# A change to a kernel

A Trainium2 kernel in raw Bass. Each change is traced through the code before it is run; then its result is given, and at the end why.

## The inputs

The reference program's inputs, by name, type and shape:

~~~text
x: float32 [16, 224, 512]
ctx_768: float32 [16, 750, 384]
L0_xattn_Wq: float32 [512, 512]
L0_xattn_bq: float32 [512]
L0_xattn_Wk: float32 [512, 384]
L0_xattn_bk: float32 [512]
L0_xattn_Wv: float32 [512, 384]
L0_xattn_bv: float32 [512]
L0_xattn_Wo: float32 [512, 512]
L0_xattn_bo: float32 [512]
L0_ffn_w1: float32 [8, 512, 256]
L0_ffn_b1: float32 [8, 256]
L0_ffn_w2: float32 [8, 256, 512]
L0_ffn_b2: float32 [8, 512]
L0_ffn_centroids: float32 [8, 512]
L0_ffn_w_route: float32 [8, 512]
~~~

## The kernel

This version passes the check below. Parts that the changes do not touch are left out, as marked.

~~~python
from contextlib import ExitStack
import concourse.bass as bass
from concourse import mybir
F32 = mybir.dt.float32
F32R = mybir.dt.float32r
ALU = mybir.AluOpType
ACT = mybir.ActivationFunctionType
AX = mybir.AxisListType
P = 128
B, NQ, D = 16, 224, 512
NKV, C = 750, 384
H, HD = 16, 32
SCALE = 1.0 / float(HD) ** 0.5
EPS = 1e-5
DC, CC = D // P, C // P
QT, QP = 2, NQ // 2
KT, KP = 6, NKV // 6
# ... lines 18 to 23 left out
I32 = mybir.dt.int32
RSQRT_SEED = float(0x5F3759DF)
RSQRT_STEPS = 12
SCRATCH = {}
def rsqrt(dve, done, before, src, eps, guard, v, y, tmp, first=0, last=RSQRT_STEPS):
# ... lines 29 to 31 left out
    for _ in range(3):
# ... lines 33 to 42 left out
def wait_all(eng, *waits):
    counts = [n if isinstance(n, int) else eng.snap(eng.to_reg(n)) for _, n in waits]
    for (semaphore, _), n in zip(waits, counts):
# ... lines 46 to 52 left out
PROLOGUE = (["xT0", "xT1"] + [k + s for s in ("_0", "_1") for k in ("K0", "K1", "Q")]
# ... lines 54 to 59 left out
        if kind[0] in "xV" or (t >= 2 and kind in ("K0", "K1", "Q")) or (t == 3 and kind == "mT"):
            return False
    return True
def unit_table():
# ... lines 64 to 68 left out
    base = {"prologue": 0, "first": len(PROLOGUE)}
# ... lines 70 to 81 left out
def attention_phase(nc, x, ctxT, wqT, bq, wkT, bk, wvT, bv, woT, bo, ident, x1):
    with ExitStack() as es:
        def sb(name, shape, dt=F32):
            return es.enter_context(nc.sbuf_tensor(name, shape, dt))
        def sem(name):
            return es.enter_context(nc.semaphore(name))
# ... lines 88 to 94 left out
        ones = sb("ones", [P, HD])
# ... lines 96 to 108 left out
        psum_p = sb("psum_p", [P, GH, NQ])
        mx, mneg = sb("mx", [P, 2 * GH]), sb("mneg", [2 * GH, QP], F32R)
        o_s, rec = sb("o_s", [P, NQ]), sb("rec", [P, NQ])
        oT_h, oT_l = sb("oT_h", [P, NG, NQ], F32R), sb("oT_l", [P, NG, NQ], F32R)
        S = es.enter_context(nc.psum_tensor("S", [P, 3, 512], F32))
        X = es.enter_context(nc.psum_tensor("X", [P, 2, 512], F32))
        O = es.enter_context(nc.psum_tensor("O", [P, 512], F32))
        M = es.enter_context(nc.psum_tensor("M", [P, 2, 512], F32))
        w_in = [sem(f"w_in_{n}") for n in "kqvo"]
        c_in = sem("c_in")
        cleared = sem("cleared")
        w_hi, w_lo = sem("w_hi"), sem("w_lo")
# ... lines 121 to 133 left out
        m_in = sem("m_in")
        x_full, max_done = sem("x_full"), sem("max_done")
        s_full, exp_done = sem("s_full"), sem("exp_done")
        pv_done = sem("pv_done")
        sum_step = sem("sum_step")
# ... lines 139 to 145 stand in the diff
        raw_k = pr[:].rearrange("p a b c n -> p (a b c n)")[:, 0:CC * D]
        raw_q = pr[:].rearrange("p a b c n -> p (a b c n)")[:, CC * D:CC * D + DC * D]
        raw_v = v01[:].rearrange("p a n -> p (a n)")
        raw_o = v23[:].rearrange("p a b n -> p (a b n)")[:, 0:DC * D]
        def v_of(t, par):
# ... lines 151 to 153 left out
        def batches(eng, one):
            one(0, "first", 0)
            with eng.Fori(0, (B - 2) // 2) as pair:
                one(pair * 2 + 1, "mid", 1)
                one(pair * 2 + 2, "mid", 0)
            one(B - 1, "last", 1)
        def has(part, t, kind):
            return (t, kind) in PARTS[part]
        def wait_full(eng, part, b, t, kind):
            bank, count = misc(part, b, t, kind)
            eng.wait_ge(misc_full[bank], count + 1)
            return bank
        def wait_freed(eng, part, b, t, *kinds):
            for semaphore, count in freed(part, b, t, *kinds):
                eng.wait_ge(semaphore, count)
        def freed(part, b, t, *kinds):
            last = dict(misc(part, b, t, kind) for kind in kinds)
            return [(misc_free[bank], count + 1) for bank, count in last.items()]
# ... lines 172 to 175 left out
        with nc.Block() as block:
            @block.sync
            def _(sp):
                def load_w(n, dst, src):
                    sp.dma_start(dst.rearrange("p (c n) -> p c n", n=D),
                                 src.rearrange("(c p) n -> p c n", p=P)).then_inc(w_in[n], 16)
# ... lines 182 to 185 left out
                def stack_q(t):
                    for row, src in ((0, qh_s), (HD, qh_s), (2 * HD, ql_s)):
                        sp.dma_start(qst[row:row + HD, GH * t:GH * (t + 1), :].bitcast(F32),
                                     src[:, :].bitcast(F32)).then_inc(qst_in, 16)
                def stack_k(t):
                    for row, src in ((0, kh_s), (2 * HD, kh_s), (HD, kl_s)):
                        sp.dma_start(kst[row:row + HD, GH * t:GH * (t + 1), :].bitcast(F32),
                                     src[:, :].bitcast(F32)).then_inc(kst_in, 16)
# ... lines 194 to 200 left out
                for dst, src in ((id_s[:, :], ident), (bk_s[:, :], bk), (bq_s[:, :], bq), (bv_s[:, :], bv),
                                 (bo_s[:, :], bo.partition_broadcast(P))):
                    sp.dma_start(dst, src).then_inc(c_in, 16)
# ... lines 204 to 250 left out
                sp.wait_ge(x1_out, 32 * (B - 1))
                load_x(B - 1)
                wait_freed(sp, "epilogue", 0, 0, "O0", "O1")
                sp.dma_start(x1v[B - 1], xb[0:QP, :, :]).then_inc(x1_out, 16)
                sp.dma_start(accv[B - 1], xb[0:QP, :, :]).then_inc(x1_out, 16)
                sp.wait_ge(x1_out, 32 * B)
            @block.gpsimd
            def _(pool):
                def ctx_lo_part(b, c):
                    pool.wait_ge(ctx_hi, CC * b + c + 1)
                    pool.tensor_tensor(out=ctx_l[:, c, :], in0=ctx_r[:, c % 2, :], in1=ctx_h[:, c, :],
                                       op=ALU.subtract).then_inc(ctx_lo, 1)
                def add_chunk(g, p, buf):
                    pool.wait_ge(exp_done, 12 * g + 4 * p + 4)
                    tiles = [pr[0:KP, buf, :, i, :] for i in range(2)]
                    if p == 0:
                        pool.tensor_tensor(out=psum_p[0:KP, :, :], in0=tiles[0], in1=tiles[1],
                                           op=ALU.add).then_inc(sum_step, 1)
                        return
                    for i in range(2):
                        pool.wait_ge(sum_step, 5 * g + 2 * p - 1 + i)
                        pool.tensor_tensor(out=psum_p[0:KP, :, :], in0=psum_p[0:KP, :, :], in1=tiles[i],
                                           op=ALU.add).then_inc(sum_step, 1)
                def add_bo():
                    for qt in range(QT):
                        pool.tensor_tensor(out=xb[0:QP, qt, :], in0=xb[0:QP, qt, :], in1=bo_s[0:QP, :],
                                           op=ALU.add).then_inc(bo_added, 1)
# ... lines 278 to 301 left out
                pool.wait_ge(x_in, 16 * 2 * B)
                add_bo()
            @block.scalar
            def _(act):
                def w_split(dst, raw, scale, n):
                    act.wait_ge(w_in[n], 16)
                    act.activation(dst[:, :, :], raw.rearrange("p (c n) -> p c n", n=D), ACT.Copy,
                                   scale=scale).then_inc(w_hi, 1)
# ... lines 310 to 317 left out
                def k_hi(part, b, t, kind, g, tg, i):
                    off, w = KHALF[i]
                    bank = wait_full(act, part, b, t, kind)
                    act.activation(kh_s[:, off:off + w], M[:, bank, 0:w], ACT.Identity,
                                   bias=bk_s[:, tg:tg + 1]).then_inc(kh_done, 1)
                def q_hi(part, b, t, kind, g, tg):
                    bank = wait_full(act, part, b, t, kind)
                    act.activation(qh_s[:, :], M[:, bank, 0:NQ], ACT.Identity,
                                   bias=bq_s[:, tg:tg + 1]).then_inc(qh_done, 1)
                def max_out(part, b, t):
                    bank, _ = misc(part, b, t, "mT")
# ... lines 329 to 444 left out
            def _(dve):
# ... lines 446 to 470 left out
                def xT_rest(part, b, t, i, n):
                    bank, _ = misc(part, b, t, f"xT{i}")
# ... lines 473 to 477 left out
                def k_lo(part, b, t, kind, g, tg, i):
                    off, w = KHALF[i]
                    bank, _ = misc(part, b, t, kind)
# ... lines 481 to 484 left out
                def q_lo(part, b, t, kind, g, tg):
                    bank, _ = misc(part, b, t, kind)
# ... lines 487 to 515 left out
                def normalise(part, b, t, g):
                    bank, count = misc(part, b, t, "den")
# ... lines 518 to 600 left out
            def _(pe):
                def claim(part, b, t, kind):
                    bank, count = misc(part, b, t, kind)
# ... lines 604 to 648 left out
                def transpose_max(part, b, t, g):
                    bank, full = claim(part, b, t, "mT")
                    pe.wait_ge(max_done, 8 * (g + 1))
                    pe.transpose(M[0:2 * GH, bank, 0:QP], mx[0:QP, :], id_s[0:QP, 0:QP]).then_inc(full, 1)
# ... lines 653 to 656 left out
                pe.wait_ge(w_lo, 1)
                for g in range(2):
                    project_k("prologue", 0, 0, f"K0_{g}", g, 0)
                    project_k("prologue", 0, 0, f"K1_{g}", g, 1)
                    if g == 0:
                        pe.wait_ge(w_lo, 2)
# ... lines 663 to 665 left out
                pe.wait_ge(w_lo, 3)
# ... lines 667 to 672 left out
                pe.wait_ge(w_lo, 4)
# ... lines 674 to 782 left out
                values(4 * B - 1, NG - 1, 1, 2)
                denominators("epilogue", 0, 0, 4 * B - 1)
                for qt in range(QT):
                    project_o("epilogue", 0, 0, qt, B)
E, DE = 8, 256
FT = E * DE // P
TB = 512
NM = TB // P
# ... lines 791 to 804 stand in the diff
            return es.enter_context(nc.sbuf_tensor(name, shape, dt))
# ... lines 806 to 812 stand in the diff
        b1_th, b1_tl = sb("b1_th", [2 * E, P], F32R), sb("b1_tl", [2 * E, P], F32R)
        rows = sb("rows", [P, 2, NM, ROW])
        xTf = sb("xTf", [P, DC, TB])
        stage = sb("stage", [P, 2, 2 * D])
        id_s = sb("id2_s", [P, P])
# ... lines 818 to 825 stand in the diff
        vrec, settled = sb("bvrec", [P, NM]), sb("bsettled", [P, 1])
# ... lines 827 to 841 stand in the diff
        hTs = sb("hTs", [P, 2, 2, 2, P], F32R)
# ... lines 843 to 851 stand in the diff
        Y = es.enter_context(nc.psum_tensor("Y", [P, 2, 512], F32))
        fold = [Y[:, 0, :], Y[:, 1, :], M[:, 0, :], M[:, 1, :]]
        c_in, b1_in, b2_in = sem("c_in"), sem("b1_in"), sem("b2_in")
        made, cleared, masks = sem("made"), sem("ecleared"), sem("masks")
        b1_full, b1_hi, b1_lo, b1_both = sem("b1_full"), sem("b1_hi"), sem("b1_lo"), sem("b1_both")
        dump_out = sem("dump_out")
        cent_ss, newton_c, cent_done = sem("cent_ss"), sem("newton_c"), sem("cent_done")
        rw_full, rw_done = sem("rw_full"), sem("rw_done")
        w_in = [sem("ew_in0"), sem("ew_in1")]
        w_hi, w_lo = sem("ew_hi"), sem("ew_lo")
# ... lines 862 to 866 left out
        route, gap_exp = sem("route"), sem("gap_exp")
        place, sums_full = sem("place"), sem("sums_full")
        hot, hot_used = sem("hot"), sem("hot_used")
        table_done, which_done = sem("table_done"), sem("which_done")
        g_in = [sem(f"g_in{n}") for n in range(XG)]
        gate_read = sem("gate_read")
        t_full, xh_done, xl_done = sem("t_full"), sem("xh_done"), sem("xl_done")
# ... lines 874 to 880 stand in the diff
        pieces = []
        for e in range(E):
            for i, (w, hi, lo, n) in enumerate(((w1, w1_h, w1_l, DE), (w2, w2_h, w2_l, D))):
                raw = stage[:, i, :].rearrange("p (c n) -> p c n", n=n)
                pieces.append((w[e].rearrange("(c p) n -> p c n", p=P), hi[:, e], lo[:, e], raw))
        with nc.Block() as block:
            @block.sync
# ... lines 888 to 909 stand in the diff
                sp.dma_start(b1_hl[1:2, :, :].bitcast(F32), b1_tl[:, :].bitcast(F32)).then_inc(b1_both, 16)
# ... lines 911 to 925 stand in the diff
            @block.gpsimd
            def _(pool):
                pool.memset(xg[:, 0, :], 0.0).then_inc(cleared, 1)
                pool.memset(b1_hl[:, :, :].bitcast(F32), 0.0).then_inc(cleared, 1)
                pool.memset(ones[:, :], 1.0).then_inc(made, 1)
                pool.memset(ones_r[:, :].bitcast(F32), 1.0).then_inc(made, 1)
                pool.iota(iota[:, :], [[1, P]], base=0, channel_multiplier=0,
                          allow_small_or_imprecise_dtypes=True).then_inc(made, 1)
                pool.iota(lane[:, :], [[1, 1]], base=DUMP + 1, channel_multiplier=1,
# ... lines 935 to 946 stand in the diff
                        pool.wait_ge(gate_read, i - XG + 1)
                    pool.indirect_dma_start(out=xg[:, i % XG, :], out_offset=None, in_=xn_d[:, :],
                                            in_offset=bass.IndirectOffsetOnAxis(ap=table_i[:, i:i + 1], axis=0)
# ... lines 950 to 969 stand in the diff
                    _, hi, _, raw = pieces[n]
# ... lines 971 to 977 stand in the diff
                act.activation(rw[:, :, :], HT[:, 0, 0:2 * E * DC].rearrange("p (c e) -> p c e", e=2 * E),
                               ACT.Copy).then_inc(rw_done, 1)
                for k in range(NB):
                    for c in range(DC):
                        act.wait_ge(fold_full, DC * k + c + 1)
                        if c == 0 and k:
                            act.wait_ge(lg_full, k)
                        act.activation(xTf[:, c, :], fold[c], ACT.Copy).then_inc(fold_out, 1)
                    w_part(2 * k)
                    act.wait_ge(route, ROUTE_STEPS * k + GAP_STEP)
                    act.activation(gap[:, :], gap[:, :], ACT.Exp).then_inc(gap_exp, 1)
                    w_part(2 * k + 1)
                for n in range(2 * NB, W_PIECES):
                    w_part(n)
                def x_high(i):
# ... lines 993 to 995 left out
                    act.activation(xTs[:, 0, i % 2, :, :], M[:, i % 2, :].rearrange("p (c n) -> p c n", n=P),
# ... lines 997 to 1002 left out
                def h_high(i):
                    act.wait_ge(ht_full, i + 1)
                    if i >= 2:
                        act.wait_ge(y_full, i - 1)
                    act.activation(hTs[:, 0, i % 2, :, :], HT[:, i % 2, 0:DE].rearrange("p (c n) -> p c n", n=P),
                                   ACT.Copy).then_inc(hh_done, 1)
# ... lines 1009 to 1017 stand in the diff
                x_high(1)
                gelu(0)
                h_high(0)
                for i in range(TILES):
                    if i + 2 < TILES:
                        x_high(i + 2)
                    if i + 1 < TILES:
                        gelu(i + 1)
                        h_high(i + 1)
                    y_scale(i)
            @block.vector
# ... lines 1029 to 1035 stand in the diff
                rsqrt(dve, newton_c, 0, css[:, :], NORM_EPS2, ALU.max, cve[:, :], cinv[:, :], ctmp[:, :])
                dve.tensor_scalar(rc[0:E, :], rc[0:E, :], cinv[:, 0:1], None, ALU.mult).then_inc(cent_done, 1)
                dve.wait_ge(b1_hi, 1)
                dve.tensor_tensor(out=b1_tl[:, :], in0=HT[0:2 * E, 1, 0:P], in1=b1_th[:, :],
                                  op=ALU.subtract).then_inc(b1_lo, 1)
                def normalise(k):
                    x = rows[:, k % 2, :, :]
                    r = rs[:, k % 2, :]
                    n = LN_STEPS * k
                    dve.wait_ge(x_in[k % 2], 16 * (k // 2 + 1))
                    for m in range(NM):
                        dve.bn_stats(stats[:, m, :], x[:, m, 0:D]).then_inc(ln_stat, 1)
# ... lines 1048 to 1052 left out
                    dve.tensor_scalar(ve[:, 0:NM], mv[:, :, 1], EPS, None, ALU.add).then_inc(newton, 1)
                    dve.wait_ge(newton, n + 1)
                    dve.reciprocal(vrec[:, :], ve[:, 0:NM]).then_inc(newton, 1)
                    dve.wait_ge(newton, n + 2)
                    dve.scalar_tensor_tensor(out=ve[:, NM:2 * NM], in0=mv[:, :, 1], scalar=float(D), in1=vrec[:, :],
                                             op0=ALU.mult, op1=ALU.mult).then_inc(newton, 1)
# ... lines 1059 to 1061 left out
                    dve.tensor_scalar(r.bitcast(I32), ve[:, :].bitcast(I32), 1, None,
                                      ALU.logical_shift_right).then_inc(newton, 1)
                    dve.wait_ge(newton, n + 5)
                    dve.tensor_scalar(r.bitcast(I32), r.bitcast(I32), -1.0, RSQRT_SEED, ALU.mult,
                                      ALU.add).then_inc(newton, 1)
                    for i in range(3):
                        dve.wait_ge(newton, n + 6 + 3 * i)
                        dve.tensor_tensor(out=rtmp[:, :], in0=r, in1=r, op=ALU.mult).then_inc(newton, 1)
                        dve.wait_ge(newton, n + 7 + 3 * i)
                        dve.scalar_tensor_tensor(out=rtmp[:, :], in0=rtmp[:, :], scalar=-0.5, in1=ve[:, :],
                                                 op0=ALU.mult, op1=ALU.mult).then_inc(newton, 1)
                        dve.wait_ge(newton, n + 8 + 3 * i)
                        dve.scalar_tensor_tensor(out=r, in0=rtmp[:, :], scalar=1.5, in1=r, op0=ALU.add,
                                                 op1=ALU.mult).then_inc(newton, 1)
                    dve.wait_ge(newton, n + LN_STEPS)
                    for m in range(NM):
                        dve.tensor_scalar(x[:, m, 0:D], x[:, m, 0:D], mv[:, m, 0:1], r[:, m:m + 1], ALU.subtract,
                                          ALU.mult).then_inc(xn_done, 1)
                def choose(k):
                    n = ROUTE_STEPS * k
# ... lines 1082 to 1088 stand in the diff
                    dve.wait_ge(route, n + 1)
                    dve.tensor_tensor(out=logit[:, :, :], in0=logit[:, :, :], in1=lg[:, :, E:2 * E],
                                      op=ALU.add).then_inc(route, 1)
                    dve.wait_ge(route, n + 2)
                    dve.tensor_copy(settled[:, :], id_s[:, 0:1])
                    for m in range(NM):
                        dve.max(top8[:, m, :], logit[:, m, :]).then_inc(route, 1)
                    dve.wait_ge(route, n + 6)
                    dve.tensor_tensor(out=gap[:, :], in0=top8[:, :, 1], in1=top8[:, :, 0],
                                      op=ALU.subtract).then_inc(route, 1)
                    dve.tensor_tensor(out=cand[:, :, :], in0=logit[:, :, :], in1=over_e(top8[:, :, 0:1]),
                                      op=ALU.is_equal).then_inc(route, 1)
                    dve.wait_ge(route, n + 8)
                    dve.tensor_tensor(out=cand[:, :, :], in0=cand[:, :, :], in1=first_of[:, :, :],
                                      op=ALU.mult).then_inc(route, 1)
                    dve.wait_ge(route, n + 9)
                    dve.tensor_reduce(best[:, :], cand[:, :, :], AX.X, ALU.max).then_inc(route, 1)
                    dve.wait_ge(route, n + 10)
                    dve.tensor_tensor(out=p1, in0=cand[:, :, :], in1=over_e(best[:, :].unsqueeze(2)),
                                      op=ALU.is_equal).then_inc(route, 1)
                    dve.wait_ge(route, n + 11)
                    dve.tensor_tensor(out=cand[:, :, :], in0=logit[:, :, :], in1=over_e(top8[:, :, 1:2]),
                                      op=ALU.is_ge).then_inc(route, 1)
                    dve.wait_ge(route, n + 12)
                    dve.tensor_tensor(out=cand[:, :, :], in0=cand[:, :, :], in1=p1, op=ALU.subtract).then_inc(route, 1)
                    dve.wait_ge(route, n + 13)
                    dve.tensor_tensor(out=cand[:, :, :], in0=cand[:, :, :], in1=first_of[:, :, :],
                                      op=ALU.mult).then_inc(route, 1)
                    dve.wait_ge(route, n + 14)
                    dve.tensor_reduce(best[:, :], cand[:, :, :], AX.X, ALU.max).then_inc(route, 1)
# ... lines 1119 to 1138 stand in the diff
                for k in range(NB):
                    if k + 1 < NB:
# ... lines 1141 to 1194 stand in the diff
                        dve.wait_ge(hot_used, j - HOTS + 1)
                    dve.tensor_scalar(hot_row[:, j % HOTS, :], iota[:, :], low[:, j:j + 1], None,
                                      ALU.is_equal).then_inc(hot, 1)
# ... lines 1198 to 1206 stand in the diff
                    dve.wait_ge(xh_done, i + 1)
                    dve.tensor_tensor(out=xTs[:, 1, i % 2, :, :], in0=M[:, i % 2, :].rearrange("p (c n) -> p c n", n=P),
                                      in1=xTs[:, 0, i % 2, :, :], op=ALU.subtract).then_inc(xl_done, 1)
                def h_low(i):
                    dve.wait_ge(hh_done, i + 1)
                    dve.tensor_tensor(out=hTs[:, 1, i % 2, :, :],
                                      in0=HT[:, i % 2, 0:DE].rearrange("p (c n) -> p c n", n=P),
                                      in1=hTs[:, 0, i % 2, :, :], op=ALU.subtract).then_inc(hl_done, 1)
                def expert_of(i):
                    return dve.value_load(which_i[0:1, i:i + 1], min_val=0, max_val=E - 1)
                def gate_column(i, e):
                    dve.wait_ge(g_in[i % XG], 16 * (i // XG + 1))
                    if i >= 4:
                        dve.wait_ge(y_done, i - 3)
                    dve.tensor_copy(gate_c[:, i % 4:i % 4 + 1], xg[:, i % XG, bass.ds(e + D, 1)]).then_inc(gate_read, 1)
                def y_bias(i, e):
# ... lines 1223 to 1225 left out
                    dve.tensor_tensor(out=y_raw[:, i % 2, :], in0=Y[:, i % 2, :], in1=b2_all[:, e, :],
                                      op=ALU.add).then_inc(y_read, 1)
                dve.wait_ge(which_done, 1)
# ... lines 1229 to 1234 left out
                for i in range(TILES):
                    if i + 2 < TILES:
                        x_low(i + 2)
                    y_bias(i, e)
                    if i + 1 < TILES:
# ... lines 1240 to 1243 left out
            def _(pe):
                pe.wait_ge(c_in, 16 * 4)
                pe.transpose(HT[0:2 * E, 1, 0:P], b1_s[:, :], id_s[:, :]).then_inc(b1_full, 1)
                pe.wait_ge(cent_done, 1)
                for c in range(DC):
                    last = pe.transpose(HT[:, 0, 2 * E * c:2 * E * (c + 1)], rc[:, P * c:P * (c + 1)], id_s[0:2 * E, 0:2 * E])
                last.then_inc(rw_full, 1)
                pe.wait_ge(rw_done, 1)
                for k in range(NB):
                    pe.wait_ge(xn_done, NM * (k + 1))
                    for c in range(DC):
                        if k:
                            pe.wait_ge(fold_out, DC * (k - 1) + c + 1)
# ... lines 1257 to 1260 left out
                    pe.wait_ge(fold_out, DC * (k + 1))
                    if k >= 2:
                        pe.wait_ge(route, ROUTE_STEPS * (k - 2) + 2)
                    for m in range(NM):
                        for c in range(DC):
                            last = pe.matmul(HP[:, k % 2, 2 * E * m:2 * E * (m + 1)], xTf[:, c, P * m:P * (m + 1)],
                                             rw[:, c, :], start=c == 0, stop=c == DC - 1)
# ... lines 1268 to 1276 stand in the diff
                    pe.wait_ge(hot, 2 * (j + 1))
                    pe.matmul(HT[:, 0, 0:SLOTS], hot_row[:, j % HOTS, :], hot_col[:, j % HOTS, :], start=j == 0,
                              stop=j == 2 * NT - 1).then_inc(hot_used, 1)
                def fold_x(i):
                    pe.wait_ge(g_in[i % XG], 16 * (i // XG + 1))
                    if i >= 2:
                        pe.wait_ge(xl_done, i - 1)
                    for c in range(DC):
                        last = pe.transpose(M[:, i % 2, P * c:P * (c + 1)], xg[:, i % XG, P * c:P * (c + 1)], id_s[:, :])
                    last.then_inc(t_full, 1)
                def up(i, e):
# ... lines 1288 to 1292 left out
                    for c in range(DC):
                        pe.matmul(h, xTs[:, 0, i % 2, c, :], w1_h[:, e, c, :], start=False, stop=False)
                        pe.matmul(h, xTs[:, 0, i % 2, c, :], w1_l[:, e, c, :], start=False, stop=False)
                        last = pe.matmul(h, xTs[:, 1, i % 2, c, :], w1_h[:, e, c, :], start=False, stop=c == DC - 1)
                    last.then_inc(h_full, 1)
                def fold_h(i):
# ... lines 1299 to 1301 left out
                    for j in range(2):
                        last = pe.transpose(HT[:, i % 2, P * j:P * (j + 1)], hid[:, i % 2, P * j:P * (j + 1)], id_s[:, :])
# ... lines 1304 to 1316 left out
                pe.wait_ge(which_done, 1)
                pe.wait_ge(table_done, 1)
                pe.wait_ge(b1_both, 32)
                pe.wait_ge(w_lo, W_PIECES)
# ... lines 1321 to 1340 left out
    order = np.arange(D).reshape(NG, GH, HD).transpose(0, 2, 1).reshape(-1)
# ... lines 1342 to 1371 left out
~~~

## The check

Each version is built for the chip and then run in the instruction-level simulator with its race detector on. The run must end, and the outputs must be finite and agree with the reference within bounds. A version can fail by a data race, a semaphore race, a deadlock, NaN or inf, wrong values, a read of memory that it has not written, or a refusal by the build. The simulator fills memory that was never written with NaN and refuses most reads of bytes that still belong to an earlier tile.

## Change 1, to the kernel above

~~~diff
--- before.py
+++ after.py
@@ -139,7 +139,7 @@
         ocopy_done, on_done = sem("ocopy_done"), sem("on_done")
         oh_done, ol_done = sem("oh_done"), sem("ol_done")
         xv = x.rearrange("(b t p) d -> b p t d", t=QT, p=QP)
-        SCRATCH["acc"] = nc.dram_tensor("acc", (B * NQ + P, D), F32, kind="Internal").ap()
+        SCRATCH["acc"] = nc.dram_tensor("acc", (B * NQ + 4 * P, D), F32, kind="Internal").ap()
         x1v = x1.rearrange("(b t p) d -> b p t d", t=QT, p=QP)
         accv = SCRATCH["acc"][0:B * NQ, :].rearrange("(b t p) d -> b p t d", t=QT, p=QP)
         ctxv = ctxT.rearrange("b (c p) n -> b c p n", p=P)
@@ -791,14 +791,15 @@
 NB = B * NQ // TB
 NT = B * NQ // P
 NORM_EPS2 = 1e-24
-TILES = (2 * B * NQ + E * (P - 1)) // P
-SLOTS = 64
+HALF_TILES = (B * NQ + E * (P - 1)) // P
+TILES = 2 * HALF_TILES
+SLOTS = 72
 ROW = D + E
 DUMP = B * NQ
 W_PIECES = 2 * E
-XG = 3
-HOTS = 16
-LN_STEPS, ROUTE_STEPS, GAP_STEP = 15, 23, 7
+XG, YO = 6, 4
+HOTS = 14
+LN_STEPS, ROUTE_STEPS, GAP_STEP = 15, 22, 7
 def expert_phase(nc, x1, w1, b1, w2, b2, centroids, w_route, ident, gates_dram, out):
     with ExitStack() as es:
         def sb(name, shape, dt=F32):
@@ -806,7 +807,7 @@
         def sem(name):
             return es.enter_context(nc.semaphore(name))
         acc = SCRATCH["acc"]
-        xn_d = nc.dram_tensor("xn_d", (DUMP + P, ROW), F32, kind="Internal").ap()
+        xn_d = nc.dram_tensor("xn_d", (DUMP + YO * P, ROW), F32, kind="Internal").ap()
         w1_h, w1_l = sb("w1_h", [P, E, DC, DE], F32R), sb("w1_l", [P, E, DC, DE], F32R)
         w2_h, w2_l = sb("w2_h", [P, E, 2, D], F32R), sb("w2_l", [P, E, 2, D], F32R)
         b1_s, b1_hl = sb("b1_s", [P, 2 * E]), sb("b1_hl", [P, E, DE], F32R)
@@ -818,8 +819,8 @@
         upper, ones, ones_r = sb("upper", [P, P]), sb("ones2", [P, P]), sb("ones_r", [P, P], F32R)
         iota, lane, token = sb("iota", [P, P]), sb("lane", [P, 1]), sb("token", [P, NT])
         first_of = sb("first_of", [P, NM, E])
-        rc, rw = sb("rc", [2 * E, D]), sb("rw", [P, DC, 2 * E])
-        squares = sb("squares", [E, D])
+        rc, rw = xTf[0:2 * E, 1, :], sb("rw", [P, DC, 2 * E])
+        squares = xTf[0:E, 0, :]
         css, cve, cinv, ctmp = sb("css", [E, 1]), sb("cve", [E, 1]), sb("cinv", [E, 1]), sb("ctmp", [E, 1])
         stats, mv = sb("bstats", [P, NM, 6]), sb("bmv", [P, NM, 2])
         ve, rs, rtmp = sb("bve", [P, 2 * NM]), sb("brs", [P, 2, 2 * NM]), sb("brtmp", [P, 2 * NM])
@@ -827,15 +828,13 @@
         logit, top8 = sb("logit", [P, NM, E]), sb("top8", [P, NM, 8])
         cand, best, gtmp = sb("cand", [P, NM, E]), sb("best", [P, NM]), sb("gtmp", [P, NM, E])
         gap, g1, g2 = sb("gap", [P, NM]), sb("g1", [P, NM]), sb("g2", [P, NM])
-        pick1, pick2, mask = sb("pick1", [P, NT, E]), sb("pick2", [P, NT, E]), sb("mask", [P, NT, E])
-        total, run = sb("total", [P, NT, E]), sb("run", [P, E, NT])
-        slot, prod = sb("slot", [P, NT, E]), sb("prod", [P, NT, E])
-        count, tiles_f = sb("count", [P, E], I32), sb("tiles_f", [P, E])
-        ends, bases = sb("ends", [P, E]), sb("bases", [P, E])
+        picks = sb("picks", [P, 2, NT, E])
+        count, tiles_f = sb("count", [P, 2, E], I32), sb("tiles_f", [P, 2, E])
+        ends, bases = sb("ends", [P, 2, E]), sb("bases", [P, 2, E])
         spot, spot_i, low_i = sb("spot", [P, 2 * NT]), sb("spot_i", [P, 2 * NT], I32), sb("low_i", [P, 2 * NT], I32)
         low, high = sb("low", [P, 2 * NT]), sb("high", [P, 2 * NT])
         past, which, which_i = sb("past", [1, SLOTS, E - 1]), sb("which", [1, SLOTS]), sb("which_i", [1, SLOTS], I32)
-        table_i, empty = sb("table_i", [P, SLOTS], I32), sb("empty", [P, SLOTS])
+        table_i, empty, pad = sb("table_i", [P, SLOTS], I32), sb("empty", [P, SLOTS]), sb("pad", [P, SLOTS])
         xg = sb("xg", [P, XG, ROW])
         xTs = sb("xTs", [P, 2, 2, DC, P], F32R)
         hid = sb("hid", [P, 2, DE])
@@ -843,9 +842,12 @@
         gate_c = sb("gate_c", [P, 4])
         b2_all = rows[:].rearrange("p a m n -> p (a m n)")[:, 0:E * D].rearrange("p (e n) -> p e n", n=D)
         y_raw = stage[:, 0, :].rearrange("p (a n) -> p a n", n=D)
-        y_out = stage[:, 1, :].rearrange("p (a n) -> p a n", n=D)
+        spare = xg[:, 1:XG, :].rearrange("p a n -> p (a n)")[:, 0:8 * NT * E].rearrange("p (w i n) -> p w i n", w=4, i=2)
+        total, slot, prod = (spare[:, w].rearrange("p i (t e) -> p i t e", e=E) for w in range(3))
+        run = spare[:, 3].rearrange("p i (e t) -> p i e t", e=E)
+        y_out = xTf[:, 0:YO, :]
         hot_row = xTs[:].rearrange("p a b c n -> p (a b c) n")
-        hot_col = hTs[:].rearrange("p a b c n -> p (a b c n)").rearrange("p (s n) -> p s n", n=SLOTS)
+        hot_col = hTs[:].rearrange("p a b c n -> p (a b c n)")[:, 0:HOTS * SLOTS].rearrange("p (s n) -> p s n", n=SLOTS)
         M = es.enter_context(nc.psum_tensor("XT", [P, 2, 512], F32))
         HP = es.enter_context(nc.psum_tensor("HP", [P, 2, 512], F32))
         HT = es.enter_context(nc.psum_tensor("HT", [P, 2, 512], F32))
@@ -874,7 +876,7 @@
         h_full, gelu_done = sem("h_full"), sem("gelu_done")
         ht_full, hh_done, hl_done = sem("ht_full"), sem("hh_done"), sem("hl_done")
         y_full, y_read, y_done = sem("y_full"), sem("y_read"), sem("y_done")
-        added = sem("added")
+        added = [sem(f"added{n}") for n in range(YO)]
         out_done = sem("out_done")
         x1v = x1.rearrange("(k m p) d -> k p m d", m=NM, p=P)
         xnv = xn_d[0:DUMP, :].rearrange("(k m p) d -> k p m d", m=NM, p=P)
@@ -888,22 +890,16 @@
             def _(sp):
                 def load_x(k):
                     sp.dma_start(rows[:, k % 2, :, 0:D], x1v[k]).then_inc(x_in[k % 2], 16)
-                def load_w(n):
-                    if n >= 2:
-                        sp.wait_ge(w_hi, n - 1)
-                        sp.wait_ge(w_lo, n - 1)
-                    src, _, _, raw = pieces[n]
-                    sp.dma_start(raw, src).then_inc(w_in[n % 2], 16)
                 load_x(0)
                 for dst, src in ((rc[0:E, :], centroids), (rc[E:2 * E, :], w_route), (id_s[:, :], ident),
                                  (b1_s[:, :], b1)):
                     sp.dma_start(dst, src).then_inc(c_in, 16)
                 load_x(1)
-                load_w(0)
-                load_w(1)
                 sp.wait_ge(cleared, 2)
-                sp.dma_start(xn_d[DUMP:DUMP + P, :], xg[:, 0, :]).then_inc(dump_out, 16)
-                sp.dma_start(acc[DUMP:DUMP + P, :], xg[:, 0, 0:D]).then_inc(dump_out, 16)
+                for n in range(YO):
+                    spare_rows = slice(DUMP + P * n, DUMP + P * (n + 1))
+                    sp.dma_start(xn_d[spare_rows, :], xg[:, 0, :]).then_inc(dump_out, 16)
+                    sp.dma_start(acc[spare_rows, :], xg[:, 0, 0:D]).then_inc(dump_out, 16)
                 sp.wait_ge(b1_hi, 1)
                 sp.dma_start(b1_hl[0:1, :, :].bitcast(F32), b1_th[:, :].bitcast(F32)).then_inc(b1_both, 16)
                 sp.wait_ge(b1_lo, 1)
@@ -911,15 +907,14 @@
                 for k in range(NB):
                     sp.wait_ge(route, ROUTE_STEPS * (k + 1))
                     sp.dma_start(xnv[k], rows[:, k % 2, :, :]).then_inc(row_out[k % 2], 16)
-                    load_w(2 * k + 2)
                     if k + 2 < NB:
                         sp.wait_ge(row_out[k % 2], 16 * (k // 2 + 1))
                         load_x(k + 2)
-                    load_w(2 * k + 3)
                 sp.wait_ge(row_out[0], 16 * 4)
                 sp.wait_ge(row_out[1], 16 * 3)
                 sp.dma_start(b2_all, b2.rearrange("(a e) n -> a e n", a=1).broadcast_to([P, E, D])).then_inc(b2_in, 16)
-                sp.wait_ge(added, 16 * TILES)
+                for n in range(YO):
+                    sp.wait_ge(added[n], 16 * len(range(n, TILES, YO)))
                 sp.dma_start(out.rearrange("(p q) d -> p (q d)", p=P),
                              acc[0:DUMP, :].rearrange("(p q) d -> p (q d)", p=P)).then_inc(out_done, 16)
                 sp.wait_ge(out_done, 16)
@@ -935,12 +930,22 @@
                           allow_small_or_imprecise_dtypes=True).then_inc(made, 1)
                 pool.iota(token[:, :], [[P, NT]], base=1, channel_multiplier=1,
                           allow_small_or_imprecise_dtypes=True).then_inc(made, 1)
+                pool.iota(pad[:, :], [[0, SLOTS // YO], [P, YO]], base=DUMP + 1, channel_multiplier=1,
+                          allow_small_or_imprecise_dtypes=True).then_inc(made, 1)
                 pool.iota(first_of[:, :, :], [[0, NM], [-1, E]], base=E, channel_multiplier=0,
                           allow_small_or_imprecise_dtypes=True).then_inc(made, 1)
+                def load_w(n):
+                    src, _, _, raw = pieces[n]
+                    pool.dma_start(raw, src).then_inc(w_in[n % 2], 16)
+                load_w(0)
+                load_w(1)
                 for n in range(W_PIECES):
                     _, hi, lo, raw = pieces[n]
                     pool.wait_ge(w_hi, n + 1)
                     pool.tensor_tensor(out=lo, in0=raw, in1=hi, op=ALU.subtract).then_inc(w_lo, 1)
+                    if n + 2 < W_PIECES:
+                        pool.wait_ge(w_lo, n + 1)
+                        load_w(n + 2)
                 def gather(i):
                     if i >= XG:
                         pool.wait_ge(t_full, i - XG + 1)
@@ -950,20 +955,21 @@
                                             ).then_inc(g_in[i % XG], 16)
                 pool.wait_ge(row_out[0], 16 * 4)
                 pool.wait_ge(row_out[1], 16 * 3)
-                pool.wait_ge(dump_out, 32)
+                pool.wait_ge(dump_out, 32 * YO)
                 pool.wait_ge(table_done, 1)
                 for i in range(XG):
                     gather(i)
                 for i in range(TILES):
+                    if i and i - 1 + XG < TILES:
+                        gather(i - 1 + XG)
+                    if i == HALF_TILES:
+                        for n in range(YO):
+                            pool.wait_ge(added[n], 16 * len(range(n, HALF_TILES, YO)))
                     pool.wait_ge(y_done, i + 1)
-                    if i:
-                        pool.wait_ge(added, 16 * i)
                     pool.indirect_dma_start(out=acc[:, :],
                                             out_offset=bass.IndirectOffsetOnAxis(ap=table_i[:, i:i + 1], axis=0),
-                                            in_=y_out[:, i % 2, :], in_offset=None,
-                                            compute_op=ALU.add).then_inc(added, 16)
-                    if i + XG < TILES:
-                        gather(i + XG)
+                                            in_=y_out[:, i % YO, :], in_offset=None,
+                                            compute_op=ALU.add).then_inc(added[i % YO], 16)
             @block.scalar
             def _(act):
                 def w_part(n):
@@ -971,7 +977,7 @@
                     act.wait_ge(w_in[n % 2], 16 * (n // 2 + 1))
                     act.activation(hi, raw, ACT.Copy).then_inc(w_hi, 1)
                 act.wait_ge(c_in, 16 * 4)
-                act.activation(squares[:, :], rc[0:E, :], ACT.Square, accum_out=css[:, :]).then_inc(cent_ss, 1)
+                act.activation(squares, rc[0:E, :], ACT.Square, accum_out=css[:, :]).then_inc(cent_ss, 1)
                 act.wait_ge(b1_full, 1)
                 act.activation(b1_th[:, :], HT[0:2 * E, 1, 0:P], ACT.Copy).then_inc(b1_hi, 1)
                 act.wait_ge(rw_full, 1)
@@ -1009,9 +1015,9 @@
                 def y_scale(i):
                     act.wait_ge(y_read, i + 1)
                     act.wait_ge(gate_read, i + 1)
-                    if i >= 2:
-                        act.wait_ge(added, 16 * (i - 1))
-                    act.activation(y_out[:, i % 2, :], y_raw[:, i % 2, :], ACT.Identity,
+                    if i >= YO:
+                        act.wait_ge(added[i % YO], 16 * (i // YO))
+                    act.activation(y_out[:, i % YO, :], y_raw[:, i % 2, :], ACT.Identity,
                                    scale=gate_c[:, i % 4:i % 4 + 1]).then_inc(y_done, 1)
                 act.wait_ge(table_done, 1)
                 x_high(0)
@@ -1029,7 +1035,7 @@
             def _(dve):
                 def over_e(ap):
                     return ap.broadcast_to([P, NM, E])
-                dve.wait_ge(made, 6)
+                dve.wait_ge(made, 7)
                 dve.tensor_scalar(upper[:, :], iota[:, :], float(DUMP + 1), lane[:, 0:1], ALU.add,
                                   ALU.is_gt).then_inc(masks, 1)
                 dve.wait_ge(cent_ss, 1)
@@ -1082,7 +1088,7 @@
                     lg = HP[:, k % 2, 0:NM * 2 * E].rearrange("p (m e) -> p m e", e=2 * E)
                     r = rs[:, k % 2, NM:2 * NM]
                     ts = slice(NM * k, NM * (k + 1))
-                    p1, p2 = pick1[:, ts, :], pick2[:, ts, :]
+                    p1, p2 = picks[:, 0, ts, :], picks[:, 1, ts, :]
                     dve.wait_ge(lg_full, k + 1)
                     dve.tensor_tensor(out=logit[:, :, :], in0=lg[:, :, 0:E], in1=over_e(r.unsqueeze(2)),
                                       op=ALU.mult).then_inc(route, 1)
@@ -1119,20 +1125,18 @@
                     dve.wait_ge(route, n + 15)
                     dve.tensor_tensor(out=p2, in0=cand[:, :, :], in1=over_e(best[:, :].unsqueeze(2)),
                                       op=ALU.is_equal).then_inc(route, 1)
-                    dve.wait_ge(route, n + 16)
-                    dve.tensor_tensor(out=mask[:, ts, :], in0=p1, in1=p2, op=ALU.add).then_inc(route, 1)
                     dve.wait_ge(gap_exp, k + 1)
                     dve.tensor_scalar(g1[:, :], gap[:, :], 1.0, None, ALU.add).then_inc(route, 1)
+                    dve.wait_ge(route, n + 17)
+                    dve.reciprocal(g1[:, :], g1[:, :]).then_inc(route, 1)
                     dve.wait_ge(route, n + 18)
-                    dve.reciprocal(g1[:, :], g1[:, :]).then_inc(route, 1)
+                    dve.tensor_tensor(out=g2[:, :], in0=gap[:, :], in1=g1[:, :], op=ALU.mult).then_inc(route, 1)
                     dve.wait_ge(route, n + 19)
-                    dve.tensor_tensor(out=g2[:, :], in0=gap[:, :], in1=g1[:, :], op=ALU.mult).then_inc(route, 1)
-                    dve.wait_ge(route, n + 20)
                     dve.tensor_tensor(out=gtmp[:, :, :], in0=p1, in1=over_e(g1[:, :].unsqueeze(2)),
                                       op=ALU.mult).then_inc(route, 1)
                     dve.tensor_tensor(out=cand[:, :, :], in0=p2, in1=over_e(g2[:, :].unsqueeze(2)),
                                       op=ALU.mult).then_inc(route, 1)
-                    dve.wait_ge(route, n + 22)
+                    dve.wait_ge(route, n + 21)
                     dve.tensor_tensor(out=rows[:, k % 2, :, D:ROW], in0=gtmp[:, :, :], in1=cand[:, :, :],
                                       op=ALU.add).then_inc(route, 1)
                 normalise(0)
@@ -1141,54 +1145,63 @@
                         normalise(k + 1)
                     choose(k)
                 def by_t(ap):
-                    return ap.rearrange("p (t e) -> p t e", e=E)
+                    return ap.rearrange("p (i t e) -> p i t e", i=2, e=E)
                 dve.wait_ge(sums_full, 1)
-                dve.tensor_copy(total[:, :, :], by_t(M[:, 1, 0:NT * E])).then_inc(place, 1)
+                dve.tensor_copy(total[:, :, :, :], by_t(M[:, 1, 0:2 * NT * E])).then_inc(place, 1)
                 dve.wait_ge(place, 1)
-                for e in range(E):
-                    dve.tensor_tensor_scan(run[:, e, :], ones[:, 0:NT], total[:, :, e], 0.0, ALU.mult,
-                                           ALU.add).then_inc(place, 1)
-                dve.wait_ge(place, 9)
-                dve.tensor_scalar(count[:, :], run[:, :, NT - 1], float(P - 1), None, ALU.add).then_inc(place, 1)
-                dve.wait_ge(place, 10)
-                dve.tensor_scalar(count[:, :], count[:, :], 7, None, ALU.logical_shift_right).then_inc(place, 1)
-                dve.wait_ge(place, 11)
-                dve.tensor_copy(tiles_f[:, :], count[:, :]).then_inc(place, 1)
-                dve.wait_ge(place, 12)
-                dve.tensor_tensor_scan(ends[:, :], ones[:, 0:E], tiles_f[:, :], 0.0, ALU.mult, ALU.add).then_inc(place, 1)
-                dve.wait_ge(place, 13)
-                dve.tensor_tensor(out=bases[:, :], in0=ends[:, :], in1=tiles_f[:, :], op=ALU.subtract).then_inc(place, 1)
-                dve.tensor_tensor(out=prod[:, :, :], in0=by_t(M[:, 0, 0:NT * E]), in1=total[:, :, :],
+                for i in range(2):
+                    for e in range(E):
+                        dve.tensor_tensor_scan(run[:, i, e, :], ones[:, 0:NT], total[:, i, :, e], 0.0, ALU.mult,
+                                               ALU.add).then_inc(place, 1)
+                dve.wait_ge(place, 17)
+                dve.tensor_scalar(count[:, :, :], run[:, :, :, NT - 1], float(P - 1), None, ALU.add).then_inc(place, 1)
+                dve.wait_ge(place, 18)
+                dve.tensor_scalar(count[:, :, :], count[:, :, :], 7, None, ALU.logical_shift_right).then_inc(place, 1)
+                dve.wait_ge(place, 19)
+                dve.tensor_copy(tiles_f[:, :, :], count[:, :, :]).then_inc(place, 1)
+                dve.wait_ge(place, 20)
+                for i in range(2):
+                    dve.tensor_tensor_scan(ends[:, i, :], ones[:, 0:E], tiles_f[:, i, :], float(HALF_TILES * i),
+                                           ALU.mult, ALU.add).then_inc(place, 1)
+                dve.wait_ge(place, 22)
+                dve.tensor_tensor(out=bases[:, :, :], in0=ends[:, :, :], in1=tiles_f[:, :, :],
                                   op=ALU.subtract).then_inc(place, 1)
-                dve.wait_ge(place, 15)
-                dve.tensor_tensor(out=prod[:, :, :], in0=prod[:, :, :], in1=run[:, :, :].rearrange("p e t -> p t e"),
-                                  op=ALU.add).then_inc(place, 1)
-                dve.wait_ge(place, 16)
-                dve.scalar_tensor_tensor(out=slot[:, :, :], in0=bases[:, :].unsqueeze(1).broadcast_to([P, NT, E]),
-                                         scalar=float(P), in1=prod[:, :, :], op0=ALU.mult, op1=ALU.add).then_inc(place, 1)
-                for i, pick in enumerate((pick1, pick2)):
-                    dve.wait_ge(place, 17 + 2 * i)
-                    dve.tensor_tensor(out=prod[:, :, :], in0=pick[:, :, :], in1=slot[:, :, :],
-                                      op=ALU.mult).then_inc(place, 1)
-                    dve.wait_ge(place, 18 + 2 * i)
-                    dve.tensor_reduce(spot[:, NT * i:NT * (i + 1)], prod[:, :, :], AX.X, ALU.add).then_inc(place, 1)
-                dve.wait_ge(place, 21)
+                dve.tensor_tensor(out=prod[:, :, :, :], in0=by_t(M[:, 0, 0:2 * NT * E]), in1=total[:, :, :, :],
+                                  op=ALU.subtract).then_inc(place, 1)
+                dve.wait_ge(place, 24)
+                for i in range(2):
+                    dve.tensor_tensor(out=prod[:, i, :, :], in0=prod[:, i, :, :],
+                                      in1=run[:, i, :, :].rearrange("p e t -> p t e"), op=ALU.add).then_inc(place, 1)
+                dve.wait_ge(place, 26)
+                for i in range(2):
+                    dve.scalar_tensor_tensor(out=slot[:, i, :, :], in0=bases[:, i, :].unsqueeze(1).broadcast_to([P, NT, E]),
+                                             scalar=float(P), in1=prod[:, i, :, :], op0=ALU.mult,
+                                             op1=ALU.add).then_inc(place, 1)
+                dve.wait_ge(place, 28)
+                dve.tensor_tensor(out=prod[:, :, :, :], in0=picks[:, :, :, :], in1=slot[:, :, :, :],
+                                  op=ALU.mult).then_inc(place, 1)
+                dve.wait_ge(place, 29)
+                dve.tensor_reduce(spot[:, :].rearrange("p (i t) -> p i t", i=2), prod[:, :, :, :], AX.X,
+                                  ALU.add).then_inc(place, 1)
+                dve.wait_ge(place, 30)
                 dve.tensor_copy(spot_i[:, :], spot[:, :]).then_inc(place, 1)
-                dve.wait_ge(place, 22)
+                dve.wait_ge(place, 31)
                 dve.tensor_scalar(low_i[:, :], spot_i[:, :], P - 1, None, ALU.bitwise_and).then_inc(place, 1)
-                dve.wait_ge(place, 23)
+                dve.wait_ge(place, 32)
                 dve.tensor_scalar(spot_i[:, :], spot_i[:, :], 7, None, ALU.logical_shift_right).then_inc(place, 1)
                 dve.tensor_copy(low[:, :], low_i[:, :]).then_inc(place, 1)
-                dve.wait_ge(place, 25)
+                dve.wait_ge(place, 34)
                 dve.tensor_copy(high[:, :], spot_i[:, :]).then_inc(place, 1)
-                dve.tensor_tensor(out=past[:, :, :],
-                                  in0=iota[0:1, 0:SLOTS].unsqueeze(2).broadcast_to([1, SLOTS, E - 1]),
-                                  in1=ends[0:1, 0:E - 1].unsqueeze(1).broadcast_to([1, SLOTS, E - 1]),
-                                  op=ALU.is_ge).then_inc(place, 1)
-                dve.wait_ge(place, 27)
-                dve.tensor_reduce(which[:, :], past[:, :, :], AX.X, ALU.add).then_inc(place, 1)
-                dve.wait_ge(place, 28)
-                dve.tensor_copy(which_i[:, :], which[:, :]).then_inc(which_done, 1)
+                for i in range(2):
+                    tiles = slice(HALF_TILES * i, HALF_TILES * (i + 1))
+                    dve.tensor_tensor(out=past[:, tiles, :],
+                                      in0=iota[0:1, tiles].unsqueeze(2).broadcast_to([1, HALF_TILES, E - 1]),
+                                      in1=ends[0:1, i, 0:E - 1].unsqueeze(1).broadcast_to([1, HALF_TILES, E - 1]),
+                                      op=ALU.is_ge).then_inc(place, 1)
+                dve.wait_ge(place, 37)
+                dve.tensor_reduce(which[:, 0:TILES], past[:, 0:TILES, :], AX.X, ALU.add).then_inc(place, 1)
+                dve.wait_ge(place, 38)
+                dve.tensor_copy(which_i[:, 0:TILES], which[:, 0:TILES]).then_inc(which_done, 1)
                 for j in range(2 * NT):
                     t = j % NT
                     if j >= HOTS:
@@ -1198,9 +1211,9 @@
                     dve.tensor_scalar(hot_col[:, j % HOTS, :], iota[:, 0:SLOTS], high[:, j:j + 1], token[:, t:t + 1],
                                       ALU.is_equal, ALU.mult).then_inc(hot, 1)
                 dve.wait_ge(hot_used, 2 * NT)
-                dve.tensor_scalar(empty[:, :], HT[:, 0, 0:SLOTS], 0.0, lane[:, 0:1], ALU.is_equal,
-                                  ALU.mult).then_inc(place, 1)
-                dve.wait_ge(place, 29)
+                dve.scalar_tensor_tensor(out=empty[:, :], in0=HT[:, 0, 0:SLOTS], scalar=0.0, in1=pad[:, :],
+                                         op0=ALU.is_equal, op1=ALU.mult).then_inc(place, 1)
+                dve.wait_ge(place, 39)
                 dve.scalar_tensor_tensor(out=table_i[:, :], in0=HT[:, 0, 0:SLOTS], scalar=-1.0, in1=empty[:, :],
                                          op0=ALU.add, op1=ALU.add).then_inc(table_done, 1)
                 def x_low(i):
@@ -1268,9 +1281,9 @@
                     last.then_inc(lg_full, 1)
                 pe.wait_ge(masks, 1)
                 pe.wait_ge(route, ROUTE_STEPS * NB)
-                flat = mask[:, :, :].rearrange("p t e -> p (t e)")
-                pe.matmul(M[:, 1, 0:NT * E], ones[:, :], flat, start=True, stop=True)
-                pe.matmul(M[:, 0, 0:NT * E], upper[:, :], flat, start=True, stop=True).then_inc(sums_full, 1)
+                flat = picks[:, :, :, :].rearrange("p i t e -> p (i t e)")
+                pe.matmul(M[:, 1, 0:2 * NT * E], ones[:, :], flat, start=True, stop=True)
+                pe.matmul(M[:, 0, 0:2 * NT * E], upper[:, :], flat, start=True, stop=True).then_inc(sums_full, 1)
                 pe.wait_ge(b1_hi, 1)
                 pe.wait_ge(b1_lo, 1)
                 for j in range(2 * NT):
~~~

### Trace

1. The hunks, in order.
 - `acc` grows from `B * NQ + P` to `B * NQ + 4 * P` rows.
 - Constants: `HALF_TILES`, `TILES`, `SLOTS` 72, `XG` 6, `YO` 4, `HOTS` 14, `ROUTE_STEPS` 22.
 - `xn_d` grows to `DUMP + YO * P` rows.
 - `rc`, `squares` and `y_out` become views of `xTf`; `total`, `slot`, `prod` and `run` become views of `xg[:, 1:XG]`; `picks` replaces `pick1`, `pick2` and `mask`; `pad` is new; `hot_col` is cut to HOTS*SLOTS.
 - `added` becomes four semaphores.
 - sync: weight loads leave, eight dump DMAs, final waits on each `added[n]`.
 - gpsimd: `pad` iota, weight loads, reordered gathers, scatters no longer serialised one by one.
 - scalar: `squares`, `y_scale` waits. vector: `made` 7, the route and place sequences, `empty`. tensor: two matmuls 448 columns wide.

2. Constants. NT = 3584/128 = 28. HALF_TILES = (3584 + 8*127)//128 = 4600//128 = 35, and TILES = 70, below SLOTS = 72. With one pick per token in each half, the sum of ceil(n_e/128) is at most 35, so neither half overflows. `hot_col` needs 14*72 = 1008 of the 1024 elements in `hTs`; `hot_row` uses 14 of 16 rows. `spare` needs 8*28*8 = 1792 of 5*520 = 2600. All fit.

3. Space. Added: `xg` 6240 B, `picks` 1792, `pad` 288, other slot-sized and per-expert tensors under 500. Removed: 2688 for the picks and mask, 3584 for total/run/slot/prod, 4096 for `rc` and `squares`. Use falls by over 1 KiB.

4. Does `rc` in `xTf[0:2*E, 1, :]` collide with the first fold evacuation? ScalarE writes `xTf[:, c, :]` only after its wait on `rw_full`, which `last.then_inc(rw_full, 1)` raises on the last transpose reading `rc`; TensorE completes matmuls in program order. `squares` raises `cent_ss`, which VectorE awaits before `cent_done`, which TensorE awaits before those transposes. That chain also orders the write over `squares`.

5. Does `y_out` overwrite `xTf` while the router still reads it? The last reads are the logit matmuls of k = 6, closed by `lg_full`, then `route`, `sums_full`, `place` and `table_done`, which ScalarE awaits before any `y_scale`. Ordered.

6. Are the `spare` views safe against gathers into `xg[:, 1..5]`? VectorE waits through `place` 39 before raising `table_done`; gpsimd waits `table_done` before `gather(0)`. `xg[:, 0]` is outside the views, and its dump reads are closed by `pool.wait_ge(dump_out, 32 * YO)`: 8 DMAs of 16 make 128 = 32*4. Each view is fully written before its first read.

7. Route counts. logit 1 and 2, four maxima 6, gap 7, cand 8, mult 9, best 10, p1 11, cand 12 to 14, best 15, p2 16, g1 17, reciprocal 18, g2 19, gtmp 20, cand 21, rows 22. The waits n+17, n+18, n+19 and n+21 match. The dropped wait n+16 guarded only the removed mask sum; n+19 covers `p2` and the `cand` it read.

8. Place counts. copy 1, scans 17, count 18, shift 19, tiles_f 20, ends 22, bases 23, prod 24, adds 26, slots 28, product 29, reduce 30, spot_i 31, low_i 32, shift 33, low 34, high 35, past 37, which 38, empty 39. Every wait agrees. The Trainium skill's Vector engine page warns that the drain does not make a same-engine read-after-write safe; each dependent pair here has a wait. The first `hot_col` write reads `high` after wait 38, covering 35.

9. Values. `ends[:, 1]` starts at 35, so second picks occupy tiles 35 to 69, and `past` compares each half with its own `ends`. Matmuls of 448 fp32 columns stay within one bank, and both `M` banks were evacuated, as `pe.wait_ge(fold_out, DC * (k + 1))` requires. `prod` takes one PSUM input and one SBUF input. Its contiguous 2x28x8 shape is also within three free dimensions.

10. `pad`. Pattern 18 x 4 gives 72 values, 3585 + p + 128*(s % 4), at most 4096. Empty slots yield rows 3584 to 4095, inside both DRAM tensors, which are zeroed there. `made` now counts 7 with `pad`. `empty` has one PSUM and one SBUF input.

11. Weight loads on gpsimd. After piece n, gpsimd has waited `w_hi` n+1 and `w_lo` n+1, the two readers of that buffer, before `load_w(n + 2)`. ScalarE waits `w_in[n % 2]` at 16*(n//2+1), with one load in flight per semaphore. n = 13 loads piece 15; n = 14 loads none. gpsimd depends only on ScalarE, whose earlier work depends on no later gpsimd step, so no cycle arises.

12. Gather ring. gather(i-1+6) in trip i waits `t_full` i and, by the printed `gate_read` line, the gate of tile i-1. Both precede `y_done` i, which the previous trip awaited. Trip 1 issues 6, trip 35 issues 40, trip 64 issues 69. ScalarE's `x_high(i + 2)` needs a gather issued by trip i-3, so lookahead cannot block it.

13. Scatters: can two read-modify-write scatters in flight hit the same row? The Trainium skill's DMA page says an accumulate beside another access of the same bytes loses data. Within a half every token appears once. Padding of tiles i to i+3 uses different values of i % 4. Scatter i+4 needs `y_done` i+5, and `y_scale(i+4)` waited `added[i % 4]` for scatter i: i = 4 waits 16, i = 40 waits 160, i = 69 waits 272. At i = 35 the waits are 9, 9, 9 and 8 times 16, all of scatters 0 to 34, so the second half begins after the first has landed. Within one tile, padding differs by p.

14. The same waits protect `y_out[:, i % YO]`, and each `added[n]` has one increment in flight. The final totals 18, 18, 17, 17 sum to 70. `out` is copied after them. A remaining doubt is whether the race detector tracks indirect rows or treats `acc[:, :]` as wholly written; the code does not settle that, but the actual rows are disjoint.

15. Weighing: no fault was found in counts, aliases, legality or order. The riskiest new access is the overlapping accumulate into `acc`, closed by the per-half wait `pool.wait_ge(added[n], 16 * len(range(n, HALF_TILES, YO)))` and the four dump groups. The forecast is a pass, with a race report on the indirect writes as the main alternative.

Verdict before the run: it passes the check (chance of passing: 80 in 100).

### Result

The version passed the check. It also gave the right result on a Trainium2 chip.

## Why change 1 passed

A near version failed with a data race:

~~~text
RaceCondition: Single-core race (core 0)
READ(acc) without proper synchronization with prior op WRITE(acc) that updates added3 to 80, but this READ only waited on added3 >= 64. Both are SDMA packets (numbered per (queue, engine) ring, over the whole run, in the order their producers registered them): prior is packet #60 on SWDGE queue 0 (qPoolDynamic) engine 12; current is packet #66 on SWDGE queue 0 (qPoolDynamic) engine 12: same ring (engine 12), but no packet from #60 up to (not including) #66 carries DMB, and a bit on the later packet itself orders nothing before it. Remedy: DMB on the earlier packet (or one between them) if the  [cut]
[cut]
~~~

From that version to this one:

~~~diff
--- before.py
+++ after.py
@@ -140,5 +140,5 @@
         oh_done, ol_done = sem("oh_done"), sem("ol_done")
         xv = x.rearrange("(b t p) d -> b p t d", t=QT, p=QP)
-        SCRATCH["acc"] = nc.dram_tensor("acc", (B * NQ + P, D), F32, kind="Internal").ap()
+        SCRATCH["acc"] = nc.dram_tensor("acc", (B * NQ + 4 * P, D), F32, kind="Internal").ap()
         x1v = x1.rearrange("(b t p) d -> b p t d", t=QT, p=QP)
         accv = SCRATCH["acc"][0:B * NQ, :].rearrange("(b t p) d -> b p t d", t=QT, p=QP)
@@ -808,5 +808,5 @@
             return es.enter_context(nc.semaphore(name))
         acc = SCRATCH["acc"]
-        xn_d = nc.dram_tensor("xn_d", (DUMP + P, ROW), F32, kind="Internal").ap()
+        xn_d = nc.dram_tensor("xn_d", (DUMP + YO * P, ROW), F32, kind="Internal").ap()
         w1_h, w1_l = sb("w1_h", [P, E, DC, DE], F32R), sb("w1_l", [P, E, DC, DE], F32R)
         w2_h, w2_l = sb("w2_h", [P, E, 2, D], F32R), sb("w2_l", [P, E, 2, D], F32R)
@@ -835,5 +835,5 @@
         low, high = sb("low", [P, 2 * NT]), sb("high", [P, 2 * NT])
         past, which, which_i = sb("past", [1, SLOTS, E - 1]), sb("which", [1, SLOTS]), sb("which_i", [1, SLOTS], I32)
-        table_i, empty = sb("table_i", [P, SLOTS], I32), sb("empty", [P, SLOTS])
+        table_i, empty, pad = sb("table_i", [P, SLOTS], I32), sb("empty", [P, SLOTS]), sb("pad", [P, SLOTS])
         xg = sb("xg", [P, XG, ROW])
         xTs = sb("xTs", [P, 2, 2, DC, P], F32R)
@@ -897,6 +897,8 @@
                 load_x(1)
                 sp.wait_ge(cleared, 2)
-                sp.dma_start(xn_d[DUMP:DUMP + P, :], xg[:, 0, :]).then_inc(dump_out, 16)
-                sp.dma_start(acc[DUMP:DUMP + P, :], xg[:, 0, 0:D]).then_inc(dump_out, 16)
+                for n in range(YO):
+                    spare_rows = slice(DUMP + P * n, DUMP + P * (n + 1))
+                    sp.dma_start(xn_d[spare_rows, :], xg[:, 0, :]).then_inc(dump_out, 16)
+                    sp.dma_start(acc[spare_rows, :], xg[:, 0, 0:D]).then_inc(dump_out, 16)
                 sp.wait_ge(b1_hi, 1)
                 sp.dma_start(b1_hl[0:1, :, :].bitcast(F32), b1_th[:, :].bitcast(F32)).then_inc(b1_both, 16)
@@ -929,4 +931,6 @@
                 pool.iota(token[:, :], [[P, NT]], base=1, channel_multiplier=1,
                           allow_small_or_imprecise_dtypes=True).then_inc(made, 1)
+                pool.iota(pad[:, :], [[0, SLOTS // YO], [P, YO]], base=DUMP + 1, channel_multiplier=1,
+                          allow_small_or_imprecise_dtypes=True).then_inc(made, 1)
                 pool.iota(first_of[:, :, :], [[0, NM], [-1, E]], base=E, channel_multiplier=0,
                           allow_small_or_imprecise_dtypes=True).then_inc(made, 1)
@@ -952,5 +956,5 @@
                 pool.wait_ge(row_out[0], 16 * 4)
                 pool.wait_ge(row_out[1], 16 * 3)
-                pool.wait_ge(dump_out, 32)
+                pool.wait_ge(dump_out, 32 * YO)
                 pool.wait_ge(table_done, 1)
                 for i in range(XG):
@@ -1032,5 +1036,5 @@
                 def over_e(ap):
                     return ap.broadcast_to([P, NM, E])
-                dve.wait_ge(made, 6)
+                dve.wait_ge(made, 7)
                 dve.tensor_scalar(upper[:, :], iota[:, :], float(DUMP + 1), lane[:, 0:1], ALU.add,
                                   ALU.is_gt).then_inc(masks, 1)
@@ -1208,6 +1212,6 @@
                                       ALU.is_equal, ALU.mult).then_inc(hot, 1)
                 dve.wait_ge(hot_used, 2 * NT)
-                dve.tensor_scalar(empty[:, :], HT[:, 0, 0:SLOTS], 0.0, lane[:, 0:1], ALU.is_equal,
-                                  ALU.mult).then_inc(place, 1)
+                dve.scalar_tensor_tensor(out=empty[:, :], in0=HT[:, 0, 0:SLOTS], scalar=0.0, in1=pad[:, :],
+                                         op0=ALU.is_equal, op1=ALU.mult).then_inc(place, 1)
                 dve.wait_ge(place, 39)
                 dve.scalar_tensor_tensor(out=table_i[:, :], in0=HT[:, 0, 0:SLOTS], scalar=-1.0, in1=empty[:, :],
~~~

The fragile place is the scatter into `acc`. The old kernel serialised every scatter with `pool.wait_ge(added, 16 * i)`; now up to four may be in flight, since `y_scale(i)` waits only `added[i % YO]` at `16 * (i // YO)`. The deciding rule, from the Trainium skill's DMA page, is that an accumulate reads its destination and writes it later, so another access to those bytes must wait for its semaphore.

Real tokens are distinct within a half, and the two halves are separated by the waits at `i == HALF_TILES`. Padding is kept apart by `pad`: index 3584 + p + 128*(s % 4) gives any four consecutive tiles different dump blocks, and `acc` has those 4*P rows.

The near version multiplied empty slots by `lane[:, 0:1]`, so partition p of every padded tile pointed at row 3584 + p. Its message fits: `added3` reaches 80 with scatter 19, while a read had waited only for 64, which is the wait in `y_scale(19)`. The reader is likely scatter 20, 21 or 22, as the message does not name it; scatter 23 waits for 80. The message adds that sharing a ring orders nothing here.

The trace in hindsight. The forecast was right. Step 13 decided it: it asked whether two overlapping accumulates can share a row and closed tokens, padding and the half boundary separately, with step 10 supplying the range 3584 to 4095. Recounted, the waits 16, 160 and 272, the half-way counts 9, 9, 9, 8 and the totals 18, 18, 17, 17 hold. The doubt in step 14, whether the detector treats `acc[:, :]` as wholly written, is settled: overlapping scatters to distinct rows passed, and the near version was reported when padding rows repeated. No deciding step rested on left-out lines.

To carry over. When accumulating scatters are allowed to overlap, check that every index they can carry at the same time is distinct, padding rows included, and that the spacing of the padding matches the number in flight.
